# A change to a kernel

A Trainium2 kernel in raw Bass. Each change is traced through the code before it is run; then its result is given, and at the end why.

## The inputs

From the reference program:

~~~python
kernel_name = 'mk_gnn_resnorm_d4_gnn_r16_58fa3b'
~~~

The reference program's inputs, by name, type and shape:

~~~text
x: float32 [6250, 128]
src: int32 [100000]
dst: int32 [100000]
edge_weight: float32 [100000]
L0_gnn_W1: float32 [128, 128]
L0_gnn_b1: float32 [128]
L0_gnn_W2: float32 [128, 128]
L0_gnn_b2: float32 [128]
L0_gnn_W3: float32 [128, 128]
L0_gnn_b3: float32 [128]
L1_gnn_Wl: float32 [128, 128]
L1_gnn_bl: float32 [128]
L1_gnn_Wr: float32 [128, 128]
L1_gnn_br: float32 [128]
L1_gnn_We: float32 [1, 128]
L1_gnn_att: float32 [4, 32]
L1_gnn_bias: float32 [128]
L2_gnn_Wl1: float32 [128, 256]
L2_gnn_bl1: float32 [256]
L2_gnn_Wr1: float32 [128, 256]
L2_gnn_Wl2: float32 [256, 128]
L2_gnn_bl2: float32 [128]
L2_gnn_Wr2: float32 [256, 128]
L3_gnn_W1: float32 [128, 128]
L3_gnn_b1: float32 [128]
L3_gnn_W2: float32 [128, 128]
L3_gnn_b2: float32 [128]
~~~

## The kernel

This version passes the check below. Parts that the changes do not touch are left out, as marked.

~~~python
from contextlib import ExitStack
import concourse.bass as bass
from concourse import mybir
ALU = mybir.AluOpType
ACT = mybir.ActivationFunctionType
AX = mybir.AxisListType
F32 = mybir.dt.float32
I32 = mybir.dt.int32
U32 = mybir.dt.uint32
I16 = mybir.dt.int16
H16 = mybir.dt.float16
BF = mybir.dt.bfloat16
P = 128
U = 8
RING = 4
EPS = 1e-5
FAR = 1 << 20
BIG = 1e30
BU = 14
SUPER = 4
SLOTS = 15
WSLOTS = SUPER * BU + 1
HPW = 386
SWEEPS = (7, 7, 6, 6, 6, 6, 6, 6)
STRIPS = 7
TURNED = 3
def build(nc, x, src, dst, edge_weight, W1, b1, W2, b2, W3, b3, gWl, gbl, gWr, gbr, gWe, gatt, gbias,
          sWl1, sbl1, sWr1, sWl2, sbl2, sWr2, mW1, mb1, mW2, mb2, out):
    N, D = x.shape
    E = src.shape[0]
    H, HC = gatt.shape
    TILES = -(-N // P)
    CT = TILES + 1
    NC = CT * P
    CHUNKS = -(-E // P)
    VISITS = -(-(CHUNKS + TILES - 1) // (U * RING)) * U * RING
    GROUPS = VISITS // U
    ROUNDS = GROUPS // RING
    VT = -(-VISITS // P)
    COLS = -(-E // (P * 16)) * 16
    EPAD = COLS * P
    CH2 = EPAD // P
    NPAD = TILES * P
    BINS = TILES + 1
    NODES_LAST = N - (TILES - 1) * P
    TW = TILES * P
    VP = VT * P
    STEPS = COLS // U
    HALF = COLS // 2
    BLOCKS = TILES * CT
    BGROUPS = -(-(CH2 + BLOCKS - 1) // (BU * 2 * SUPER)) * 2 * SUPER
    BVIS = BGROUPS * BU
    SUPERS = BGROUPS // SUPER
    SLABS = 7
    SLAB = BVIS // SLABS
    KT = 7
    KW = CH2 // KT
    WIN = WSLOTS * P
    ADJ = BLOCKS + WSLOTS + BU
    assert D == P and CH2 == COLS and CH2 >= CHUNKS and N + P - 1 <= NC and COLS <= 2048
    assert SLAB * SLABS == BVIS and SLAB <= 512 and KW * KT == CH2 and KW <= P and STEPS % 2 == 0
    assert sum(SWEEPS) == CT and SLOTS * P <= 2048 and BVIS - CH2 >= BLOCKS
    ctx = ExitStack()
    with ctx:
        def sb(name, shape, dt=F32):
            return ctx.enter_context(nc.sbuf_tensor(name, shape, dt))
        def pb(name, shape, dt=F32):
            return ctx.enter_context(nc.psum_tensor(name, shape, dt))
        def sem(name):
            return ctx.enter_context(nc.semaphore(name))
        def dram(name, shape, dt=F32):
            return nc.dram_tensor(name, shape, dt, kind="Internal").ap()
# ... lines 73 to 76 left out
        gathered = dram("gathered", (VISITS // U * P, U * D))
        adj = dram("adj", (P, ADJ * P), H16)
        ident = sb("ident", [P, P])
        identh = sb("identh", [P, P], BF)
        ones = sb("ones", [P, P])
        lower = sb("lower", [P, P])
# ... lines 83 to 88 left out
        X = sb("X", [P, TILES, D])
        Z = sb("Z", [P, TILES, D])
        V = sb("V", [P, CT, D])
        EXT = H + H + 1
        GW = D + EXT
        EXT0 = -(-TILES * GW // 64) * 64
        QB = 2 * 7 * P
        HP0 = CT * HPW // 2
        Q1AT = -(-HP0 // 64) * 64
        RINGAT = Q1AT + QB
        BIGW = max(EXT0 + VISITS * EXT, 2 * TW, RINGAT + STRIPS * 7 * P // 2, Q1AT + CT * P // 2, WIN + P)
        big = sb("big", [P, BIGW])
        WORKW = max(CT * P + QB + 512, 4 * U * P + RING * U * GW)
        work = sb("work", [P, WORKW])
# ... lines 103 to 109 left out
        W = sb("W", [P, 15, D])
# ... lines 111 to 116 left out
        hasin = sb("hasin", [P, TILES])
        stat = sb("stat", [P, 3, TILES])
        nn = sb("nn", [P, 2, CT])
        nodei = sb("nodei", [P, CT], I32)
        cnt16 = sb("cnt16", [P, CT], H16)
        run = sb("run", [P, BINS])
        banks = pb("banks", [P, 8, 512])
        ps = banks[:, 0:4, :].rearrange("p (h b) (u f) -> p h (b u) f", h=2, f=P)
        pm = banks[:, 4:8, :].rearrange("p (h b) n -> p h (b n)", h=2)
        bh = [banks[:, 4 * h:4 * h + 4, :].rearrange("p b n -> p (b n)") for h in range(2)]
        s_const = sem("s_const")
        s_chain = sem("s_chain")
        s_go = sem("s_go")
        s_pe = sem("s_pe")
        s_ev = [sem("s_ev0"), sem("s_ev1")]
        s_edges = sem("s_edges")
        s_tail = sem("s_tail")
        s_list = sem("s_list")
        s_first = sem("s_first")
        s_rows = sem("s_rows")
        s_tv = sem("s_tv")
        s_xin = sem("s_xin")
        s_w = sem("s_w")
        s_chalf = sem("s_chalf")
        s_coh = sem("s_coh")
        s_cmm = sem("s_cmm")
        s_cols = sem("s_cols")
        s_root = sem("s_root")
        s_lane = sem("s_lane")
        s_soh = sem("s_soh")
        s_smm = sem("s_smm")
        s_sorted = sem("s_sorted")
        s_visits = sem("s_visits")
        s_boh = sem("s_boh")
        s_bmm = sem("s_bmm")
        s_bev = sem("s_bev")
        s_flush = sem("s_flush")
        s_strip = [sem(f"s_strip{j}") for j in range(STRIPS)]
        s_used = sem("s_used")
        s_bank = sem("s_bank")
        s_oc = sem("s_oc")
        s_q = sem("s_q")
        s_src = sem("s_src")
        s_hi = sem("s_hi")
        s_rest = sem("s_rest")
        s_mid = sem("s_mid")
        s_hp = sem("s_hp")
        s_turned = [sem(f"s_turned{j}") for j in range(TURNED)]
        s_xcol = [sem(f"s_xcol{j}") for j in range(8)]
        s_up = sem("s_up")
        s_tab = sem("s_tab")
        s_mean = sem("s_mean")
        s_square = sem("s_square")
        s_staged = sem("s_staged")
        s_pass = sem("s_pass")
        s_gath = [sem(f"s_gath{j}") for j in range(RING)]
        s_store = [sem(f"s_store{j}") for j in range(RING)]
        s_back = [sem(f"s_back{j}") for j in range(RING)]
        s_xlback = sem("s_xlback")
        s_oh = sem("s_oh")
        s_mm = sem("s_mm")
        s_add = sem("s_add")
        s_oT = sem("s_oT")
        s_oTc = sem("s_oTc")
        s_p1 = sem("s_p1")
        s_exp = sem("s_exp")
        s_msgs = sem("s_msgs")
        s_out = sem("s_out")
        block = ctx.enter_context(nc.Block())
        Zf, Vf = [t[:, :, :].rearrange("p t f -> p (t f)") for t in (Z, V)]
        Zi, Vi, bigi = Zf.bitcast(I32), Vf.bitcast(I32), big[:, :].bitcast(I32)
        half = lambda a, n: a.bitcast(H16)[:, 0:n]
        hi_src, chi, clo, flagp = [half(big[:, k * HALF:(k + 1) * HALF], COLS) for k in range(4)]
        lane16, pay1, pay2, chunk16 = [half(big[:, k * HALF:(k + 1) * HALF], COLS) for k in range(4, 8)]
        at = 8 * HALF
        iota8 = big[:, at:at + P * U // 2].bitcast(H16).rearrange("p (n u) -> p n u", u=U)
        at += P * U // 2
        chunkf, chunk_no = big[:, at:at + COLS], big[:, at + COLS:at + 2 * COLS]
        at += 2 * COLS
        assert at <= TW
        dst_far, src_any, src_far = [bigi[:, TW + k * COLS:TW + (k + 1) * COLS] for k in range(3)]
        w_row = big[:, TW + 3 * COLS:TW + 4 * COLS]
        tz = [Zf[:, k * COLS:(k + 1) * COLS] for k in range(8)]
        tzi = [Zi[:, k * COLS:(k + 1) * COLS] for k in range(8)]
# ... lines 201 to 210 left out
        cvi = lst[:, 32:32 + VT].bitcast(I32)
        workh = work[:, :].bitcast(H16)
        ohl = workh[:, 0:2 * P * U].rearrange("p (b n u) -> p b n u", b=2, u=U)
        ohh = workh[:, 2 * P * U:2 * P * U + 4 * CT * U].rearrange("p (b n u) -> p b n u", b=2, u=U)
        col_ps = banks[:, 0, 0:2 * CT]
        Q16 = Vf[:, 0:TILES * P].bitcast(H16).rearrange("p (a t n) -> p a t n", a=2, n=P)
        lanes = workh[:, 0:2 * P * U].rearrange("p (b n u) -> p b n u", b=2, u=U)
        scat = workh[:, 2 * P * U:6 * P * U].rearrange("p (b a n u) -> p b a n u", b=2, a=2, u=U)
        chunks = Vf[:, 0:U * COLS].bitcast(H16).rearrange("p (b u c) -> p b u c", b=2, u=U)
        sorted1, sorted2 = [banks[:, 2 * a:2 * a + 2, 0:HALF] for a in range(2)]
        two = lambda a: a.rearrange("p (b c) -> p b c", b=2)
        IOTAV = 4096
        iota_v = work[:, IOTAV:IOTAV + BVIS // 2].bitcast(I16)
        at = IOTAV + BVIS // 2
        iotab = work[:, at:at + P * BU // 2].bitcast(H16).rearrange("p (n u) -> p n u", u=BU)
        at += P * BU // 2
        runs = work[:, at:at + 16]
        runsi = runs.bitcast(I32)
        at += 16
        over_run, in_run = [half(work[:, at + k * HALF:at + (k + 1) * HALF], COLS) for k in range(2)]
        at += 2 * HALF
        lane_run = half(work[:, at:at + P // 2], P)
        ones16 = half(work[:, at + P // 2:at + P], P)
        keyc = work[:, at + P:at + P + KT]
        at += P + 8
        assert at <= WORKW and 2 * P * BU * 2 // 2 <= IOTAV and BVIS + 1 <= IOTAV
        deltas = [Vf[:, k * KT * P // 2:(k + 1) * KT * P // 2].bitcast(BF if k == 0 else H16).rearrange("p (t f) -> p t f", f=P) for k in range(3)]
        above = big[:, 0:KT * BVIS // 2].bitcast(H16).rearrange("p (t v) -> p t v", t=KT)
        marks = Zf[:, 0:BVIS].bitcast(H16).rearrange("p (a v) -> p a v", a=2)
        VC = 3 * KT * P // 2
        trow = work[0:1, 0:BVIS + 1]
        control_i = Vi[0:1, VC:VC + BGROUPS * (BU + 2)]
        control = control_i.rearrange("p (g u) -> p g u", u=BU + 2)
        starts = Zf[0:1, BVIS:BVIS + BGROUPS]
        at = VC + BGROUPS * (BU + 2)
        flush_i = Vi[0:1, at:at + SUPERS]
        assert at + SUPERS <= CT * D
        hots = workh[:, 0:2 * 2 * P * BU].rearrange("p (b a n u) -> p b a n u", b=2, a=2, u=BU)
        win = big[:, 0:WIN + P].bitcast(H16)
        hp = big[:, 0:HP0].bitcast(BF).rearrange("p (t c) -> p t c", c=HPW)
        parts = [hp[:, :, a * D:(a + 1) * D] for a in range(3)]
        OC = work[:, 0:CT * P].rearrange("p (t f) -> p t f", f=P)
        OCf = work[:, 0:CT * P]
        qbuf = [a.rearrange("p (a t n) -> p a t n", a=2, n=P) for a in (work[:, CT * P:CT * P + QB], big[:, Q1AT:Q1AT + QB])]
        strips = big[:, RINGAT:RINGAT + STRIPS * 7 * P // 2].bitcast(H16).rearrange("p (j c) -> p j c", j=STRIPS)
        turned = [a.bitcast(H16).rearrange("p (t c) -> p t c", c=P)
                  for a in (work[:, 0:CT * P // 2], work[:, CT * P // 2:CT * P], big[:, Q1AT:Q1AT + CT * P // 2])]
        hidden = [big[:, 0:TW], big[:, TW:2 * TW]]
        hid = [a.rearrange("p (t f) -> p t f", f=D) for a in hidden]
        Y = big[:, TW:2 * TW].rearrange("p (t f) -> p t f", f=D)
        accG = big[:, 0:TILES * GW]
        ext = big[:, EXT0:EXT0 + VISITS * EXT].rearrange("p (v a) -> p v a", a=EXT)
        diag = work[:, 0:2 * U * P].rearrange("p (b u f) -> p b u f", b=2, f=P)
        rows_of = work[:, 2 * U * P:2 * U * P + RING * U * GW].rearrange("p (j u f) -> p j u f", j=RING, f=GW)
        oh = work[:, 2 * U * P + RING * U * GW:4 * U * P + RING * U * GW].rearrange("p (b u f) -> p b u f", b=2, f=P)
        msg = rows_of[:, :, :, 0:D]
        def gsum(h, u):
            return banks[:, 4 * h + u // 3, (u % 3) * GW:(u % 3 + 1) * GW]
        msgf = work[:, 2 * U * P:2 * U * P + RING * U * GW]
        sc_a, sc_b = [Zf[:, k * U * D:(k + 1) * U * D].rearrange("p (u f) -> p u f", f=D) for k in range(2)]
        C5 = H + 1
        A5 = Zf[:, 0:C5 * VP].rearrange("p (c g e) -> p c g e", c=C5, g=VT)
        F5 = big[:, 0:C5 * VP].rearrange("p (c g e) -> p c g e", c=C5, g=VT)
        keyR, penF, penB, lastR = [msgf[:, k * VP:(k + 1) * VP].rearrange("p (g e) -> p g e", g=VT) for k in range(4)]
        ohf = oh.rearrange("p b u f -> p (b u f)")
        ends = msgf[:, 4 * VP:4 * VP + 5 * VT * C5].rearrange("p (q g c) -> p q g c", q=5, g=VT)
        backs = msgf[:, 4 * VP + 256:4 * VP + 256 + 3 * VT * C5].rearrange("p (q g c) -> p q g c", q=3, g=VT)
        lastT = ohf[:, 0:VP]
        tmpR = ohf[:, VP:2 * VP].rearrange("p (g e) -> p g e", g=VT)
        diagf = diag.rearrange("p b u f -> p (b u f)")
        rowbuf = [Zf[0:C5, C5 * VP:(C5 + 1) * VP], Zf[0:C5, (C5 + 1) * VP:(C5 + 2) * VP],
                  big[0:C5, C5 * VP:(C5 + 1) * VP], big[0:C5, (C5 + 1) * VP:(C5 + 2) * VP],
                  diagf[0:C5, 0:VP], diagf[0:C5, VP:2 * VP]]
        crow = [rowbuf[4], rowbuf[2], rowbuf[3]]
        small = [msgf[:, k * TILES * H:(k + 1) * TILES * H].rearrange("p (t h) -> p t h", h=H) for k in range(6)]
        c12 = msgf[:, 0:2 * TILES * H]
        selfT = big[:, EXT0:EXT0 + TW].rearrange("p (t f) -> p t f", f=D)
        def pmv(h, n=7):
            return pm[:, h, 0:n * P].rearrange("p (t f) -> p t f", f=P)
        BT = 7
        NB = TILES // BT
        assert NB * BT == TILES
        HC_N = -(-TW // 512)
        chunk_of_batch = lambda n: -(-(n + 1) * BT * P // 512) - 1
        HIDDEN = []
# ... lines 296 to 299 left out
        def staggered(first, second):
            names = []
            for n in range(NB + 1):
                names += [f"{first} {n}"] * (n < NB) + [f"{second} {n - 1}"] * (n > 0)
            return names
        ORDER = ["broadcast A", "tvA", "relA", "idxA", "weights", "degrees", "turn mW", "bins", "run", "sources"]
        ORDER += [f"deltas {a}" for a in range(3)] + ["keys"] + [f"visits {q}" for q in range(SLABS)]
# ... lines 307 to 316 left out
        BATCH = {name: n for n, name in enumerate(ORDER)}
        GO = ["sources", "firsts A", "cvA", "tvT A", "rows A", "counted columns", "degrees", "counts", "runs", "run masks", "deltas",
              "keys", "above", "controls", "carry sources", "carries", "largest", "shifted", "self shifted", "nodes"]
        def go(name):
            return GO.index(name) + 1
        UP = ["x1", "x_l", "x2", "x3", "h3", "x4"]
        TABLES = ["x_l", "x3", "h3"]
        def up(name, n=NB - 1):
            return UP.index(name) * NB + n + 1
        def stored(name):
            return (TABLES.index(name) + 1) * NB * 16
        SPLITS = [NB] * 5 + [NB + 1] * 2
        def split_no(k, n):
            return sum(SPLITS[:k]) + n
        def split_tiles(n):
            return slice(n * BT, min((n + 1) * BT, CT))
        PASSES = 5
        FIRST = [sum(SWEEPS[:w]) for w in range(len(SWEEPS))]
        def strip_no(k, w, s):
            return (k * len(SWEEPS) + w) * TILES + s
        def tile_no(k, t):
            return k * CT + t if k < PASSES else PASSES * CT + (k - PASSES) * TILES + t
        def registers(engine, row, first, n, most):
            return nc.values_load_multi_w_load_instructions(
                row[0:1, bass.ds(first, n)], engines=[engine], min_val=0, max_val=most,
                skip_runtime_bounds_check_because="the row was made from sums that the shapes bound")[1]
        EDGES = 16 * 5
        CONSTS = 16
        ADD0 = 4 * U
        FULL = E // COLS
        def tail_row(engine, to, of, s):
            engine.dma_start(to[FULL:FULL + 1, 0:E - FULL * COLS],
                             of[FULL * COLS:E].rearrange("(p c) -> p c", p=1)).then_inc(s, 16)
        @block.sync
        def _(sp):
# ... lines 352 to 381 left out
            for m in range(SUPERS):
                (to,) = registers(mybir.EngineType.SP, flush_i, m, 1, (ADJ - WSLOTS) * P)
                sp.wait_ge(s_bev, (m + 1) * SUPER + 2)
                sp.wait_ge(s_flush, 16 * (m + 2))
                sp.dma_start(adj[:, bass.ds(to, WIN)], win[:, m % 2 * WIN:(m % 2 + 1) * WIN]).then_inc(s_flush, 16)
            sp.wait_ge(s_flush, 16 * (SUPERS + 2))
            def dense_strips(k):
                for w, tiles in enumerate(SWEEPS):
                    for s in range(TILES):
                        n = strip_no(k, w, s)
                        m = n - STRIPS
                        if m >= 0:
                            if m % TILES == TILES - 1:
                                sp.wait_ge(s_bank, tile_no(m // TILES // len(SWEEPS), sum(SWEEPS[:m // TILES % len(SWEEPS) + 1]) - 1) + 1)
                            else:
                                sp.wait_ge(s_used, m + 1 - (m + 1) // TILES)
                        c = s * NC + FIRST[w] * P
                        sp.dma_start(strips[:, n % STRIPS, 0:tiles * P], adj[:, c:c + tiles * P]).then_inc(s_strip[n % STRIPS], 16)
            def rows_out(name, buf):
                k = TABLES.index(name)
                for n in range(NB):
                    sp.wait_ge(s_up, up(name, n))
                    sp.dma_start(tab[k][n * BT * P:(n + 1) * BT * P, :].rearrange("(t p) f -> p t f", p=P),
                                 buf[:, n * BT:(n + 1) * BT, :]).then_inc(s_tab, 16)
# ... lines 406 to 408 left out
            with sp.Fori(0, ROUNDS) as i:
                for j in range(RING):
                    sp.wait_ge(s_gath[j], i * (16 * U) + 16 * U)
                    sp.dma_start(gathered[bass.ds(i * (RING * P) + j * P, P), :].rearrange("p (u f) -> p u f", u=U), msg[:, j, :, :]).then_inc(s_store[j], 16)
            sp.wait_ge(s_add, U * GROUPS + ADD0)
            sp.dma_start(Z[:, :, :], tab[0].rearrange("(t p) f -> p t f", p=P)).then_inc(s_xlback, 16)
            sp.wait_ge(s_go, go("shifted"))
            def read_back(a, z):
                with sp.Fori(a, z) as i:
                    for j in range(RING):
                        sp.wait_ge(s_mm, i * RING + (GROUPS + j + 1))
                        sp.dma_start(msg[:, j, :, :], gathered[bass.ds(i * (RING * P) + j * P, P), :].rearrange("p (u f) -> p u f", u=U)).then_inc(s_back[j], 16)
            read_back(0, ROUNDS // 2)
            sp.dma_start(Z[:, :, :], tab[0].rearrange("(t p) f -> p t f", p=P)).then_inc(s_xlback, 16)
# ... lines 423 to 428 left out
            def turned_tiles(r):
                for s in range(TILES):
                    n = r * TILES + s
                    if n >= TURNED:
                        sp.wait_ge(s_bank, tile_no(PASSES + (n - TURNED) // TILES, (n - TURNED) % TILES) + 1)
                    sp.dma_start_transpose(out=turned[n % TURNED], in_=adj[:, s * NC:(s + 1) * NC]).then_inc(s_turned[n % TURNED], 16)
# ... lines 435 to 446 left out
        def _(pool):
# ... lines 448 to 457 left out
            pool.iota(iota_i, pattern=[[1, P]], base=0, channel_multiplier=0).then_inc(s_const, 1)
            pool.iota(chunk_no, pattern=[[1, COLS]], base=0, channel_multiplier=0, allow_small_or_imprecise_dtypes=True).then_inc(s_const, 1)
            pool.iota(vcol_i[:, :], pattern=[[P, VT]], base=0, channel_multiplier=1).then_inc(s_const, 1)
            pool.iota(pcol[:, :], pattern=[[1, 2]], base=0, channel_multiplier=1, allow_small_or_imprecise_dtypes=True).then_inc(s_const, 1)
            pool.iota(iota_v, pattern=[[1, BVIS]], base=1, channel_multiplier=0).then_inc(s_const, 1)
            pool.wait_ge(s_const, 13)
            pool.affine_select(out=ident[:, :], in_=ident[:, :], compare_op=ALU.not_equal, fill=1.0, base=0,
                               pattern=[[-1, P]], channel_multiplier=1).then_inc(s_const, 1)
            pool.wait_ge(s_const, 14)
            pool.tensor_copy(identh[:, :], ident[:, :]).then_inc(s_const, 1)
            pool.affine_select(out=lower[:, :], in_=ones[:, :], compare_op=ALU.is_ge, fill=0.0, base=-1,
                               pattern=[[1, P]], channel_multiplier=-1).then_inc(s_const, 1)
            pool.wait_ge(s_go, go("cvA"))
            for g in range(VT):
                for a, of in enumerate((edge_key, edge_oth, edge_w)):
                    to = rows if a == 2 else rowsi
                    pool.indirect_dma_start(to[:, g, a, :], None, of[:, :],
                                            bass.IndirectOffsetOnAxis(ap=cvi[:, g:g + 1].bitcast(U32), axis=0)).then_inc(s_rows, 16)
            with pool.Fori(0, ROUNDS) as i:
                for j in range(RING):
                    pool.wait_ge(s_staged, i * RING + (j + 1))
                    pool.sem_inc(s_pass, 1)
                    for u in range(U):
                        pool.indirect_dma_start(msg[:, j, u, :], None, tab[0][:, :],
                                                bass.IndirectOffsetOnAxis(ap=stage[:, j * U + u:j * U + u + 1].bitcast(U32), axis=0)).then_inc(s_gath[j], 16)
            def column_rows(r):
                pool.wait_ge(s_tab, stored(("x3", "h3")[r]))
                pool.wait_ge(s_pe, BATCH[f"unmap 4 {NB - 1}" if r == 0 else f"mean 0 {NB - 1}"] + 1)
                for t in range(CT):
                    pool.indirect_dma_start(V[:, t, :], None, tab[1 + r][:, :],
                                            bass.IndirectOffsetOnAxis(ap=nodei[:, t:t + 1].bitcast(U32), axis=0)).then_inc(s_xcol[t // BT], 16)
            for r in range(2):
                column_rows(r)
        @block.scalar
        def _(act):
            def root(milestone, of):
                act.wait_ge(s_go, go(milestone))
                act.activation(of, of, ACT.Sqrt).then_inc(s_root, 1)
            def roots(m):
                for n in range(NB):
                    act.wait_ge(s_mean, m * NB + n + 1)
                    for t in range(n * BT, (n + 1) * BT):
                        last = act.activation(X[:, t, :], Z[:, t, :], ACT.Square, bias=stat[:, 0, t:t + 1], accum_out=stat[:, 1, t:t + 1])
                    last.then_inc(s_square, 1)
                    act.wait_ge(s_square, m * NB + n + 1)
                    part = stat[:, 1, n * BT:(n + 1) * BT]
                    act.activation(part, part, ACT.Sqrt, bias=epsb[:, :], scale=1.0 / D).then_inc(s_root, 1)
            def evacuate(name, to, n=7):
                b = BATCH[name]
                act.wait_ge(s_pe, b + 1)
                act.copy(to, pmv(b % 2, n)).then_inc(s_ev[b % 2], 1)
            def high(k, n, of, relu):
                q = split_no(k, n)
                tiles = split_tiles(n)
                if k < PASSES:
                    act.wait_ge(s_src, q + 1)
                else:
                    act.wait_ge(s_xcol[n], 16 * (tiles.stop - tiles.start) * (k - PASSES + 1))
                act.activation(parts[0][:, tiles, :], of[:, tiles, :], ACT.Relu if relu else ACT.Copy).then_inc(s_hi, 1)
            def middle(k, n):
                q = split_no(k, n)
                tiles = split_tiles(n)
                act.wait_ge(s_rest, q + 1)
                act.copy(parts[1][:, tiles, :], V[:, tiles, :]).then_inc(s_mid, 1)
            def split(k, of, relu=False, before=lambda n: None):
                for n in range(SPLITS[k] + 1):
                    if n < SPLITS[k]:
                        before(n)
                        high(k, n, of, relu)
                    if n:
                        middle(k, n - 1)
            batch_of = lambda buf, n: buf[:, n * BT:(n + 1) * BT, :]
            act.wait_ge(s_const, 3)
            tail_row(act, dst_far, dst, s_edges)
            tail_row(act, w_row, edge_weight, s_edges)
            root("degrees", dinv[:, :])
            act.wait_ge(s_go, go("controls"))
            for g in range(BGROUPS):
                (to,) = registers(mybir.EngineType.Activation, control_i, g * (BU + 2) + BU + 1, 1, 2 * WIN - SLOTS * P)
                if g % SUPER == 0:
                    act.wait_ge(s_flush, 16 * (g // SUPER + 1))
                act.wait_ge(s_bmm, g + 3)
                act.copy(win[:, bass.ds(to, SLOTS * P)], bh[g % 2][:, 0:SLOTS * P]).then_inc(s_bev, 1)
            act.wait_ge(s_flush, 16 * (SUPERS + 2))
            split(0, Z)
            for k in range(3):
                evacuate(f"unmap {k} 0", batch_of(V, 0))
                evacuate(f"unmap {k} 1", batch_of(V, 1))
                def more(n):
                    if n + 2 < NB:
                        evacuate(f"unmap {k} {n + 2}", batch_of(V, n + 2))
                if k < 2:
                    for n in range(NB + 1):
                        if n < NB:
                            high(k + 1, n, Z, True)
                            more(n)
                        if n:
                            middle(k + 1, n - 1)
                else:
                    for n in range(NB):
                        more(n)
            roots(0)
            for n in range(NB):
                evacuate(f"turn X1 {n}", batch_of(Y, n))
            act.wait_ge(s_tab, stored("x_l"))
            with act.Fori(0, ROUNDS) as i:
                for j in range(RING):
                    act.wait_ge(s_add, i * (RING * U) + (U * (j - RING + 1) + ADD0))
                    act.copy(stage[:, j * U:(j + 1) * U], idxA[:, bass.ds(i * (RING * U) + j * U, U)]).then_inc(s_staged, 1)
                    act.wait_ge(s_oT, i * RING + (j + 1))
                    act.copy(diag[:, j % 2, :, :], pm[:, j % 2, :].rearrange("p (u f) -> p u f", f=P)).then_inc(s_oTc, 1)
            act.wait_ge(s_go, go("shifted"))
            act.activation(ext[:, :, 0:H], ext[:, :, 0:H], ACT.Exp).then_inc(s_exp, 1)
            act.wait_ge(s_go, go("self shifted"))
            act.activation(c12, c12, ACT.Exp).then_inc(s_exp, 1)
            roots(1)
            split(3, X)
            for n in range(NB):
                evacuate(f"turn X {n}", batch_of(Z, n))
# ... lines 577 to 594 left out
        def _(pe):
            pe.sem_inc(s_mm, RING)
            pe.sem_inc(s_cmm, 2)
            pe.sem_inc(s_smm, 2)
            pe.sem_inc(s_bmm, 2)
            pe.sem_inc(s_bev, 2)
            pe.wait_ge(s_const, CONSTS)
            def room(b):
                if b >= 2:
                    pe.wait_ge(s_ev[b % 2], (b - 2) // 2 + 1)
            def quiet(name):
                for h in range(2):
                    pe.wait_ge(s_ev[h], (BATCH[name] + 1 - h) // 2)
            def turn(name, sources):
                b = BATCH[name]
                room(b)
                for i, m in enumerate(sources):
                    last = pe.transpose(pm[0:m.shape[1], b % 2, i * P:i * P + m.shape[0]], m, ident[0:m.shape[0], 0:m.shape[0]])
                last.then_inc(s_pe, 1)
            def turns(name, of, ready=None):
                for n in range(NB):
                    if ready:
                        pe.wait_ge(s_up, up(ready, n))
                    turn(f"{name} {n}", [of(t) for t in range(n * BT, (n + 1) * BT)])
            def products(b, pairs):
                room(b)
                for i, ab in enumerate(pairs):
                    for n, (lhsT, rhs) in enumerate(ab):
                        last = pe.matmul(pm[:, b % 2, i * P:(i + 1) * P], lhsT, rhs, start=(n == 0), stop=(n == len(ab) - 1))
                last.then_inc(s_pe, 1)
            def product(name, n, pairs_of):
                products(BATCH[name], [pairs_of(t) for t in range(n * BT, (n + 1) * BT)])
            def clear(out):
                return pe.matmul(out, identh[:, :], win[:, 2 * WIN:2 * WIN + 1], start=True, stop=False, skip_group_check=True)
            b = BATCH["broadcast A"]
            pe.wait_ge(s_go, go("firsts A"))
            room(b)
            pe.matmul(pm[:, b % 2, 0:512], ones[0:1, :], firsts[:, 0:512], start=True, stop=True)
            pe.matmul(pm[:, b % 2, 512:COLS], ones[0:1, :], firsts[:, 512:COLS], start=True, stop=True).then_inc(s_pe, 1)
            pe.wait_ge(s_go, go("cvA"))
            turn("tvA", [tvc])
            pe.matmul(col_ps, zeros[:, :], zeros[:, 0:2 * CT], start=True, stop=False, skip_group_check=True)
            with pe.Fori(0, STEPS // 2) as i:
                for h in range(2):
                    pe.wait_ge(s_coh, i * 2 + (h + 1))
                    for u in range(U):
                        last = pe.matmul(col_ps, ohl[:, h, :, u], ohh[:, h, :, u], start=False, stop=False, skip_group_check=True)
                    last.then_inc(s_cmm, 1)
            pe.matmul(col_ps, zeros[:, :], zeros[:, 0:2 * CT], start=False, stop=True, skip_group_check=True).then_inc(s_cols, 1)
            pe.wait_ge(s_go, go("rows A"))
            turn("relA", [relR[:, g, :] for g in range(VT)])
# ... lines 646 to 650 left out
            for t in range(TILES):
                pe.matmul(pm[:, b % 2, t:t + 1], Q16[:, 0, t, :], cnt16[:, t:t + 1], start=True, stop=False)
                last = pe.matmul(pm[:, b % 2, t:t + 1], Q16[:, 1, t, :], cnt16[:, t + 1:t + 2], start=False, stop=True)
            last.then_inc(s_pe, 1)
            pe.wait_ge(s_w, 16 * 23)
# ... lines 656 to 658 left out
            room(b)
            pe.matmul(pm[:, b % 2, 0:BINS], lower[:, :], cnt, start=True, stop=True)
            pe.matmul(pm[:, b % 2, 512:512 + BINS], ones[:, :], cnt, start=True, stop=True).then_inc(s_pe, 1)
            pe.wait_ge(s_go, go("runs"))
            turn("run", [run[:, :]])
            for c in range(4):
                pe.matmul(banks[:, c, 0:HALF], zeros[:, :], chunk_no[:, 0:HALF], start=True, stop=False, skip_group_check=True)
            with pe.Fori(0, STEPS // 2) as i:
                for h in range(2):
                    pe.wait_ge(s_soh, i * 2 + (h + 1))
                    for u in range(U):
                        for a in range(2):
                            for c in range(2):
                                last = pe.matmul(banks[:, 2 * a + c, 0:HALF], scat[:, h, a, :, u], chunks[:, h, u, c * HALF:(c + 1) * HALF],
                                                 start=False, stop=False, skip_group_check=True)
                    last.then_inc(s_smm, 1)
            for c in range(4):
                last = pe.matmul(banks[:, c, 0:1], zeros[:, :], zeros[:, 0:1], start=False, stop=True, skip_group_check=True)
            last.then_inc(s_sorted, 1)
            b = BATCH["sources"]
            pe.wait_ge(s_go, go("run masks"))
            room(b)
            for c in range(2):
                to = pm[:, b % 2, c * 512:c * 512 + HALF]
                pe.matmul(to, ones16[0:BINS, :], over_run[0:BINS, c * HALF:(c + 1) * HALF], start=True, stop=False)
                last = pe.matmul(to, lane_run[0:BINS, :], in_run[0:BINS, c * HALF:(c + 1) * HALF], start=False, stop=True)
            last.then_inc(s_pe, 1)
            pe.wait_ge(s_go, go("deltas"))
            for a, d in enumerate((tz[4], tz[5], tz[6])):
                turn(f"deltas {a}", [d[:, t * KW:(t + 1) * KW] for t in range(KT)])
            pe.wait_ge(s_go, go("keys"))
            turn("keys", [tz[3][0:1, t * KW:(t + 1) * KW] for t in range(KT)])
            pe.wait_ge(s_go, go("above"))
            for q in range(SLABS):
                b = BATCH[f"visits {q}"]
                room(b)
                for to, of in ((pm[:, b % 2, 0:SLAB], (deltas[0], deltas[1])), (pm[:, b % 2, 512:512 + SLAB], (deltas[2],))):
                    for a, d in enumerate(of):
                        for t in range(KT):
                            pe.matmul(to, d[0:KW, t, :], above[0:KW, t, q * SLAB:(q + 1) * SLAB],
                                      start=(a == 0 and t == 0), stop=(a == len(of) - 1 and t == KT - 1))
                for t in range(KT):
                    last = pe.matmul(banks[0:1, b % 2, 0:SLAB], ones16[0:KW, 0:1], above[0:KW, t, q * SLAB:(q + 1) * SLAB],
                                     start=(t == 0), stop=(t == KT - 1))
                last.then_inc(s_pe, 1)
            pe.wait_ge(s_go, go("controls"))
            def group_registers(g):
                at = g * (BU + 2)
                return (registers(mybir.EngineType.PE, control_i, at, BU, (SLOTS - 1) * P)
                        + registers(mybir.EngineType.PE, control_i, at + BU, 1, 2 * WIN))
            group = group_registers(0)
            for g in range(BGROUPS):
                h = g % 2
                pe.wait_ge(s_bev, g + 1)
                pe.wait_ge(s_boh, g + 1)
                for c in range(4):
                    clear(bh[h][:, c * 512:c * 512 + 1])
                for u in range(BU):
                    pe.matmul(bh[h][:, bass.ds(group[u], P)], hots[:, h, 1, :, u], hots[:, h, 0, :, u], start=False, stop=False, skip_group_check=True)
                of = group[BU]
                if g + 1 < BGROUPS:
                    group = group_registers(g + 1)
                pe.wait_ge(s_bev, g + 2)
                pe.matmul(bh[h][:, 0:P], identh[:, :], win[:, bass.ds(of, P)], start=False, stop=True, skip_group_check=True).then_inc(s_bmm, 1)
            pe.wait_ge(s_bev, BGROUPS + 2)
            def dense(k, split, first):
                quiet(first)
                for w, tiles in enumerate(SWEEPS):
                    for s in range(TILES):
                        n = strip_no(k, w, s)
                        if w == 0 and s % BT == 0:
                            pe.wait_ge(s_hp, split_no(split, s // BT) + 1)
                        pe.wait_ge(s_strip[n % STRIPS], 16 * (n // STRIPS + 1))
                        for i in range(tiles):
                            tile = tile_no(k, FIRST[w] + i)
                            if s == 0 and tile >= 8:
                                pe.wait_ge(s_oc, tile - 7)
                            last = pe.matmul(banks[:, tile % 8, 0:3 * D], strips[:, n % STRIPS, i * P:(i + 1) * P], hp[:, s, 0:3 * D],
                                             start=(s == 0), stop=(s == TILES - 1))
                            if s == TILES - 1:
                                last.then_inc(s_bank, 1)
                        if s < TILES - 1:
                            last.then_inc(s_used, 1)
                pe.wait_ge(s_oc, tile_no(k, CT - 1) + 1)
            uses = [0]
            def unmap(name, n, pairs_of):
                pe.wait_ge(s_q, uses[0] + 1)
                q = qbuf[uses[0] % 2]
                uses[0] += 1
                products(BATCH[name], [pairs_of(n * BT + i, q[:, 0, i, :], q[:, 1, i, :]) for i in range(BT)])
            def evacuated(name):
                b = BATCH[name]
                pe.wait_ge(s_ev[b % 2], b // 2 + 1)
            for k in range(3):
                dense(k, k, f"unmap {k} 0")
                for n in range(NB + 1):
                    if n < NB:
                        unmap(f"unmap {k} {n}", n, lambda t, q0, q1: [(OC[:, t, :], q0), (OC[:, t + 1, :], q1)] + [(a[:, t, :], identh[:, :]) for a in parts])
                    if n:
                        evacuated(f"unmap {k} {n - 1}")
# ... lines 759 to 766 left out
            with pe.Fori(0, ROUNDS) as i:
                for j in range(RING):
# ... lines 769 to 771 left out
                    last.then_inc(s_oT, 1)
                    tiles = registers(mybir.EngineType.PE, tiles_row, i * (RING * U) + j * U, U, TILES - 1)
                    pe.wait_ge(s_oTc, i * RING + (j + 1))
                    pe.wait_ge(s_add, i * (RING * U) + (j * U + ADD0 - U))
                    for u, t in enumerate(tiles):
                        last = pe.matmul(ps[:, j % 2, u, :], diag[:, j % 2, u, :], Vf[:, bass.ds(t * P, P)], start=True, stop=True)
                    last.then_inc(s_mm, 1)
            pe.wait_ge(s_add, U * GROUPS + ADD0)
# ... lines 780 to 794 left out
            with pe.Fori(0, ROUNDS) as i:
                for j in range(RING):
# ... lines 797 to 799 left out
                    for u in range(U):
                        last = pe.matmul(gsum(j % 2, u), oh[:, j % 2, u, :], rows_of[:, j, u, :], start=True, stop=True)
                    last.then_inc(s_mm, 1)
            pe.wait_ge(s_add, U * GROUPS * 2 + ADD0)
# ... lines 804 to 813 left out
            for step in HIDDEN:
                b = BATCH[step]
                if step[0] == "h":
                    c, a = map(int, step.split()[1:])
                    w = min(512, TW - c * 512)
                    room(b)
                    pe.matmul(pm[:, b % 2, 0:w], W[:, 5 + a, :], Vf[:, c * 512:c * 512 + w], start=True, stop=False)
                    pe.matmul(pm[:, b % 2, 0:w], W[:, 7 + a, :], Zf[:, c * 512:c * 512 + w], start=False, stop=True).then_inc(s_pe, 1)
                else:
                    n = int(step.split()[1])
# ... lines 824 to 852 left out
        def _(dve):
            n_chain = [0]
            n_go = [0]
            def link(ins):
                n_chain[0] += 1
                ins.then_inc(s_chain, 1)
                dve.wait_ge(s_chain, n_chain[0])
            def reached(name):
                n_go[0] += 1
                assert go(name) == n_go[0], name
                dve.sem_inc(s_go, 1)
            n_up = [0]
            def arose(name, n):
                n_up[0] += 1
                assert up(name, n) == n_up[0], name
                dve.sem_inc(s_up, 1)
            def wide(a, n=D):
                return a.rearrange("p (t o) -> p t o", o=1).to_broadcast([P, a.shape[1], n])
            def over(a, n=TILES):
                return a.rearrange("p (o f) -> p o f", o=1).to_broadcast([P, n, a.shape[1]])
            def evac(name, of):
                b = BATCH[name]
                dve.wait_ge(s_pe, b + 1)
                of(pmv(b % 2))
                dve.sem_inc(s_ev[b % 2], 1)
            def evacs(name, of):
                for n in range(NB):
                    evac(f"{name} {n}", lambda s: of(n, s))
# ... lines 881 to 885 left out
            link(dve.tensor_copy(iota8, iota_f[:, :].rearrange("p (n o) -> p n o", o=1).to_broadcast([P, P, U])))
            link(dve.tensor_copy(iotab, iota_f[:, :].rearrange("p (n o) -> p n o", o=1).to_broadcast([P, P, BU])))
            dve.wait_ge(s_edges, EDGES)
            dve.wait_ge(s_tail, 16)
# ... lines 890 to 932 left out
            with dve.Fori(0, STEPS // 2) as i:
                for h in range(2):
                    first = bass.ds(i * (2 * U) + h * U, U)
                    dve.wait_ge(s_cmm, i * 2 + (h + 1))
                    dve.tensor_tensor(ohh[:, h, 0:CT, :], iota8[:, 0:CT, :], wide8(chi, first, CT), ALU.is_equal).then_inc(s_chalf, 1)
# ... lines 938 to 998 left out
            def row_of_run(s):
                link(dve.tensor_copy(runs[0:BINS, 0:1], s[0:BINS, 0, 0:1]))
# ... lines 1001 to 1009 left out
            with dve.Fori(0, STEPS // 2) as i:
                for h in range(2):
                    first = bass.ds(i * (2 * U) + h * U, U)
                    dve.wait_ge(s_smm, i * 2 + (h + 1))
                    dve.tensor_tensor(lanes[:, h, :, :], iota8, wide8(lane16, first, P), ALU.is_equal).then_inc(s_lane, 1)
                    for u in range(U):
                        dve.tensor_scalar(chunks[:, h, u, :], chunk16, chunkf[:, bass.ds(i * (2 * U) + (h * U + u), 1)], None, ALU.is_equal)
                    dve.wait_ge(s_lane, i * 2 + (h + 1))
                    dve.tensor_tensor(scat[:, h, 0, :, :], lanes[:, h, :, :], wide8(pay1, first, P), ALU.mult)
# ... lines 1019 to 1059 left out
            for q in range(SLABS):
# ... lines 1061 to 1068 left out
                dve.sem_inc(s_ev[b % 2], 1)
            firsts_of = trow[:, 0:BVIS].rearrange("p (g u) -> p g u", u=BU)[:, :, 0]
            tops = trow[:, 0:BVIS].rearrange("p (s m) -> p s m", m=BU * SUPER)[:, :, 0]
            slots = control[:, :, 0:BU]
            link(dve.tensor_tensor(slots, trow[:, 1:BVIS + 1].rearrange("p (g u) -> p g u", u=BU),
                                   firsts_of.rearrange("p (g o) -> p g o", o=1).to_broadcast([1, BGROUPS, BU]), ALU.subtract))
            link(dve.tensor_scalar(slots, slots, 7, None, ALU.logical_shift_left))
            link(dve.tensor_tensor(starts.rearrange("p (s m) -> p s m", m=SUPER), firsts_of.rearrange("p (s m) -> p s m", m=SUPER),
                                   tops.rearrange("p (s o) -> p s o", o=1).to_broadcast([1, SUPERS, SUPER]), ALU.subtract))
            link(dve.tensor_scalar(starts, starts, float(P), None, ALU.mult))
            odd = starts.rearrange("p (a m) -> p a m", m=2 * SUPER)[:, :, SUPER:2 * SUPER]
            link(dve.tensor_scalar(odd, odd, float(WIN), None, ALU.add))
            for a in range(2):
                link(dve.tensor_copy(control[:, :, BU + a], starts))
            by_super = control_i.rearrange("p (s m) -> p s m", m=SUPER * (BU + 2))[:, :, BU]
            moved = Zf[0:1, BVIS + BGROUPS:BVIS + BGROUPS + SUPERS]
            link(dve.tensor_tensor(moved[:, 1:SUPERS], tops[:, 1:SUPERS], tops[:, 0:SUPERS - 1], ALU.subtract))
            link(dve.tensor_scalar(moved[:, 1:SUPERS], moved[:, 1:SUPERS], float(P), None, ALU.mult))
            link(dve.tensor_scalar(moved[:, 2:SUPERS:2], moved[:, 2:SUPERS:2], float(WIN), None, ALU.add))
            link(dve.memset(moved[:, 0:1], float(2 * WIN)))
            link(dve.tensor_copy(by_super, moved))
            link(dve.tensor_scalar(moved, tops, float(P), None, ALU.mult))
            link(dve.tensor_copy(flush_i, moved))
            link(dve.memset(big[:, 0:WIN + P // 2], 0.0))
            for h in range(2):
                link(dve.memset(bh[h], 0.0))
            reached("controls")
            for g in range(BGROUPS):
                dve.wait_ge(s_bmm, g + 1)
                seen = marks[:, :, g * BU:(g + 1) * BU]
                dve.tensor_tensor(hots[:, g % 2, :, :, :], iotab.rearrange("p (o n) u -> p o n u", o=1).to_broadcast([P, 2, P, BU]),
                                  seen.rearrange("p a (o u) -> p a o u", o=1).to_broadcast([P, 2, P, BU]), ALU.is_equal).then_inc(s_boh, 1)
            dve.wait_ge(s_bmm, BGROUPS + 2)
            n_q = [0]
            def fill(n):
                link_q = dve.tensor_tensor(qbuf[n_q[0] % 2], iota_f[:, :].rearrange("p (a t n) -> p a t n", a=1, t=1).to_broadcast([P, 2, BT, P]),
                                           nn[:, :, n * BT:(n + 1) * BT].rearrange("p a (t o) -> p a t o", o=1).to_broadcast([P, 2, BT, P]), ALU.is_equal)
                link_q.then_inc(s_q, 1)
                n_q[0] += 1
            def rest(k, n, of, floor):
                q = split_no(k, n)
                tiles = split_tiles(n)
                dve.wait_ge(s_hi, q + 1)
                if floor:
                    last = dve.scalar_tensor_tensor(out=V[:, tiles, :], in0=of[:, tiles, :], scalar=0.0, in1=parts[0][:, tiles, :], op0=ALU.max, op1=ALU.subtract)
                else:
                    last = dve.tensor_tensor(V[:, tiles, :], of[:, tiles, :], parts[0][:, tiles, :], ALU.subtract)
                last.then_inc(s_rest, 1)
            def low(k, n):
                q = split_no(k, n)
                tiles = split_tiles(n)
                dve.wait_ge(s_mid, q + 1)
                dve.tensor_tensor(parts[2][:, tiles, :], V[:, tiles, :], parts[1][:, tiles, :], ALU.subtract).then_inc(s_hp, 1)
            def split(k, of, floor=False, before=None):
                for n in range(SPLITS[k] + 2):
                    if before and n < SPLITS[k]:
                        before(n)
                    if 0 < n <= SPLITS[k]:
                        rest(k, n - 1, of, floor)
                    if n > 1:
                        low(k, n - 2)
            def three(a):
                return a.rearrange("p (a f) -> p f a", a=3)
            def column_sums(k):
                for t in range(CT):
                    tile = tile_no(k, t)
                    dve.wait_ge(s_bank, tile + 1)
                    dve.tensor_reduce(OC[:, t, :], three(banks[:, tile % 8, 0:3 * D]), AX.X, ALU.add).then_inc(s_oc, 1)
            def scale_add(out, sums, scale, add, n):
                for i in range(BT):
                    t = n * BT + i
                    last = dve.scalar_tensor_tensor(out=out[:, t, :], in0=sums[:, i, :], scalar=scale[:, t:t + 1], in1=add(t), op0=ALU.mult, op1=ALU.add)
                link(last)
# ... lines 1142 to 1160 left out
            def scaled(n):
                link(dve.tensor_tensor(batch_of(Z, n), batch_of(X, n), wide(dinv[:, n * BT:(n + 1) * BT]), ALU.mult))
                dve.sem_inc(s_src, 1)
# ... lines 1164 to 1173 left out
                def gcn(n):
                    if n + 2 < NB:
                        dve.wait_ge(s_pe, BATCH[f"unmap {k} {n}"] + 1)
                        fill(n + 2)
                    evac(f"gcn {k} {n}", lambda s: scale_add(Z, s, dinv2 if k < 2 else dinv, lambda t: Z[:, t, :], n))
                if k < 2:
                    def before(n):
                        gcn(n)
                        dve.sem_inc(s_src, 1)
# ... lines 1183 to 1185 left out
            def x_l(n, s):
                link(dve.tensor_tensor(batch_of(Z, n), s, over(brow[:, 6, :], BT), ALU.add))
                arose("x_l", n)
# ... lines 1189 to 1191 left out
            def onehot(rel, first, j, at):
                dve.wait_ge(s_mm, at)
                dve.tensor_tensor(oh[:, j % 2, :, :], over(iota_f[:, 0:P], U),
                                  rel[:, first].rearrange("p (u o) -> p u o", o=1).to_broadcast([P, U, P]),
                                  ALU.is_equal).then_inc(s_oh, 1)
            dve.wait_ge(s_tab, stored("x_l"))
            onehot(relA, slice(0, U), 0, RING)
            with dve.Fori(0, ROUNDS) as i:
                for j in range(RING):
# ... lines 1201 to 1214 left out
                    dve.wait_ge(s_p1, at + 5)
                    dve.tensor_reduce(ext[:, bass.ds(g8 + j * U, U), 0:H], sc_a.rearrange("p u (h c) -> p u h c", h=H), AX.X, ALU.add).then_inc(s_p1, 1)
                    dve.wait_ge(s_p1, at + 6)
                    dve.wait_ge(s_store[j], i * 16 + 16)
# ... lines 1219 to 1222 left out
            def masks(s):
                link(dve.tensor_scalar(tmpR, s, 0.0, None, ALU.is_ge))
                link(dve.scalar_tensor_tensor(out=tmpR, in0=s, scalar=P - 0.5, in1=tmpR, op0=ALU.is_le, op1=ALU.mult))
                link(dve.scalar_tensor_tensor(out=keyR, in0=s, scalar=1.0, in1=tmpR, op0=ALU.add, op1=ALU.mult))
                link(dve.tensor_scalar(keyR, keyR, -1.0, None, ALU.add))
                link(dve.tensor_scalar(tmpR, tmpR, -1.0, BIG, ALU.add, ALU.mult))
# ... lines 1229 to 1237 left out
            VL = VISITS - (VT - 1) * P
            def scores_rows(h):
                def of(s):
                    link(dve.tensor_tensor(A5[:, h, 0:VT - 1, :], s[:, 0:VT - 1, :], tmpR[:, 0:VT - 1, :], ALU.add))
                    link(dve.tensor_tensor(A5[0:VL, h, VT - 1, :], s[0:VL, VT - 1, :], tmpR[0:VL, VT - 1, :], ALU.add))
                return of
# ... lines 1244 to 1292 left out
                def shift(s):
                    m = s.rearrange("p g e -> p (g e)")[:, 0:VISITS]
                    link(dve.tensor_tensor(ext[:, :, H + c], m, lastT[:, 0:VISITS], ALU.mult))
                    if c < H:
                        link(dve.tensor_tensor(ext[:, :, c], ext[:, :, c], m, ALU.subtract))
# ... lines 1298 to 1303 left out
            def matrices(first, n, j, u0):
                return dve.tensor_tensor(oh[:, j % 2, u0:u0 + n, :], over(iota_f[:, 0:P], n),
                                         relA[:, first].rearrange("p (u o) -> p u o", o=1).to_broadcast([P, n, P]), ALU.is_equal)
            def weigh(first, n, j, u0):
                m = msg[:, j, u0:u0 + n, :].rearrange("p u (h c) -> p u h c", h=H)
                w = ext[:, first, 0:H].rearrange("p u (h o) -> p u h o", o=1).to_broadcast([P, n, H, HC])
                dve.tensor_copy(rows_of[:, j, u0:u0 + n, D:GW], ext[:, first, :])
                return dve.tensor_tensor(m, m, w, ALU.mult)
# ... lines 1312 to 1390 left out
            def sage(n):
                evac(f"unmap 4 {n}", lambda s: scale_add(Z, s, degin, lambda t: Z[:, t, :], n))
                if n + 2 < NB:
                    fill(n + 2)
            layer_norm(2, "x3", sage)
            link(dve.memset(hp[:, :, 3 * D:3 * D + 1], 1.0))
            def mean(r, n):
                evac(f"mean {r} {n}", lambda s: scale_add(Z, s, degout, lambda t: brow[:, 4 + r, :], n))
                z = batch_of(Z, n)
                if r == 0:
                    link(dve.tensor_scalar(z, z, 0.0, None, ALU.max))
                else:
                    link(dve.scalar_tensor_tensor(out=z, in0=z, scalar=0.0, in1=batch_of(X, n), op0=ALU.max, op1=ALU.add))
# ... lines 1404 to 1421 left out
_INS = ["x", "src", "dst", "edge_weight", "L0_gnn_W1", "L0_gnn_b1", "L0_gnn_W2", "L0_gnn_b2", "L0_gnn_W3", "L0_gnn_b3",
# ... lines 1423 to 1425 left out
def kernel(**inputs):
# ... lines 1427 to 1432 left out
    for name in _INS:
        a = _np.ascontiguousarray(inputs[name])
        arrays[f"in_{name}_dram"] = a
        args.append(nc.dram_tensor(f"in_{name}_dram", a.shape, _mybir.dt.from_np(a.dtype), kind="ExternalInput").ap())
    shape = inputs["x"].shape
    args.append(nc.dram_tensor("out_0_dram", shape, _mybir.dt.float32, kind="ExternalOutput").ap())
# ... lines 1439 to 1442 left out
~~~

## The check

Each version is built for the chip and then run in the instruction-level simulator with its race detector on. The run must end, and the outputs must be finite and agree with the reference within bounds. A version can fail by a data race, a semaphore race, a deadlock, NaN or inf, wrong values, a read of memory that it has not written, or a refusal by the build. The simulator fills memory that was never written with NaN and refuses most reads of bytes that still belong to an earlier tile.

## Change 1, to the kernel above

~~~diff
--- before.py
+++ after.py
@@ -150,6 +150,7 @@
         s_boh = sem("s_boh")
         s_bmm = sem("s_bmm")
         s_bev = sem("s_bev")
+        s_carried = sem("s_carried")
         s_flush = sem("s_flush")
         s_strip = [sem(f"s_strip{j}") for j in range(STRIPS)]
         s_used = sem("s_used")
@@ -247,6 +248,7 @@
         assert at + SUPERS <= CT * D
         hots = workh[:, 0:2 * 2 * P * BU].rearrange("p (b a n u) -> p b a n u", b=2, a=2, u=BU)
         win = big[:, 0:WIN + P].bitcast(H16)
+        carried = big[:, WIN + P:WIN + 2 * P].bitcast(H16).rearrange("p (b n) -> p b n", b=2)
         hp = big[:, 0:HP0].bitcast(BF).rearrange("p (t c) -> p t c", c=HPW)
         parts = [hp[:, :, a * D:(a + 1) * D] for a in range(3)]
         OC = work[:, 0:CT * P].rearrange("p (t f) -> p t f", f=P)
@@ -533,10 +535,12 @@
             root("degrees", dinv[:, :])
             act.wait_ge(s_go, go("controls"))
             for g in range(BGROUPS):
+                (of,) = registers(mybir.EngineType.Activation, control_i, g * (BU + 2) + BU - 1, 1, (SLOTS - 1) * P)
                 (to,) = registers(mybir.EngineType.Activation, control_i, g * (BU + 2) + BU + 1, 1, 2 * WIN - SLOTS * P)
                 if g % SUPER == 0:
                     act.wait_ge(s_flush, 16 * (g // SUPER + 1))
                 act.wait_ge(s_bmm, g + 3)
+                act.copy(carried[:, g % 2, :], bh[g % 2][:, bass.ds(of, P)]).then_inc(s_carried, 1)
                 act.copy(win[:, bass.ds(to, SLOTS * P)], bh[g % 2][:, 0:SLOTS * P]).then_inc(s_bev, 1)
             act.wait_ge(s_flush, 16 * (SUPERS + 2))
             split(0, Z)
@@ -702,11 +706,7 @@
                                      start=(t == 0), stop=(t == KT - 1))
                 last.then_inc(s_pe, 1)
             pe.wait_ge(s_go, go("controls"))
-            def group_registers(g):
-                at = g * (BU + 2)
-                return (registers(mybir.EngineType.PE, control_i, at, BU, (SLOTS - 1) * P)
-                        + registers(mybir.EngineType.PE, control_i, at + BU, 1, 2 * WIN))
-            group = group_registers(0)
+            group = registers(mybir.EngineType.PE, control_i, 0, BU, (SLOTS - 1) * P)
             for g in range(BGROUPS):
                 h = g % 2
                 pe.wait_ge(s_bev, g + 1)
@@ -714,12 +714,13 @@
                 for c in range(4):
                     clear(bh[h][:, c * 512:c * 512 + 1])
                 for u in range(BU):
-                    pe.matmul(bh[h][:, bass.ds(group[u], P)], hots[:, h, 1, :, u], hots[:, h, 0, :, u], start=False, stop=False, skip_group_check=True)
-                of = group[BU]
+                    last = pe.matmul(bh[h][:, bass.ds(group[u], P)], hots[:, h, 1, :, u], hots[:, h, 0, :, u], start=False, stop=False, skip_group_check=True)
                 if g + 1 < BGROUPS:
-                    group = group_registers(g + 1)
-                pe.wait_ge(s_bev, g + 2)
-                pe.matmul(bh[h][:, 0:P], identh[:, :], win[:, bass.ds(of, P)], start=False, stop=True, skip_group_check=True).then_inc(s_bmm, 1)
+                    group = registers(mybir.EngineType.PE, control_i, (g + 1) * (BU + 2), BU, (SLOTS - 1) * P)
+                if g:
+                    pe.wait_ge(s_carried, g)
+                    last = pe.matmul(bh[h][:, 0:P], identh[:, :], carried[:, (g - 1) % 2, :], start=False, stop=True, skip_group_check=True)
+                last.then_inc(s_bmm, 1)
             pe.wait_ge(s_bev, BGROUPS + 2)
             def dense(k, split, first):
                 quiet(first)
~~~

### Trace

1. The diff, hunk by hunk.
 - A new semaphore, `s_carried`.
 - A new view `carried = big[:, WIN + P:WIN + 2 * P]` as fp16, two slots of 128 columns.
 - ScalarE loop: a second register `of` from `control_i` column BU-1, and a copy of `bh[g % 2][:, of:of+P]` into `carried[:, g % 2, :]`, incrementing `s_carried`, before the `win` copy.
 - TensorE: the register load drops column BU. `group_registers` is gone.
 - TensorE: `wait_ge(s_bev, g + 2)` and the carry matmul from `win` go. For g>0 there is `wait_ge(s_carried, g)` and a matmul from `carried[:, (g-1)%2]`. For g=0 there is no carry, and `last` is the final visit matmul.

2. Is column BU-1 the right slot to carry? `slots` is `trow[1:BVIS+1]` minus `firsts_of`, shifted left by 7, so control[g][BU-1] = (trow[(g+1)*BU] - trow[g*BU]) * 128. Group g+1 measures slots from trow[(g+1)*BU], so its slot 0 is exactly the block at that offset in group g. With BU = 14, group 0 ends at trow[14]; group 1 starts there. At g=3 to 4, the old `by_super` value pointed at the same block in the other window; the new copy needs no window address. The carry is taken after group g's own carry was added, so a block that spans several groups keeps its whole sum. Both paths round to fp16 once per group. The index closes.

3. Is group 0 right without a carry? The old one read offset 2*WIN, where `memset(big[:, 0:WIN + P // 2], 0.0)` left zeros. Now slot 0 has column 0 set to zero by `clear`. The other columns are written by a visit in slot 0, or keep `memset(bh[h], 0.0)`. Both are finite and equal to the old result. The missing `stop=True` matters only to a group check: every matmul here has `skip_group_check=True`, and banks 1 to 3 of each half never received a stop. The Trainium skill's PSUM page says that last_mm has no observable effect. Closed.

4. Space and legality. sum(SWEEPS) is 50, so CT = 50, TILES = 49, TW = 6272. WIN = 57*128 = 7296, so `carried` takes big columns 7424 to 7551. BIGW is at least 2*TW = 12544, so it is in bounds. P fp32 words give 256 fp16 elements, which `b=2` splits into 128 each. ScalarE may read fp32 PSUM and write fp16 SBUF. `of` is at most 14*128 = 1792, so the slice ends at 1920 and, being a multiple of 128, stays in one bank. The matmul operands are bf16 `identh` and fp16 moving data, the same types as before.

5. Who else uses big 7424 to 7551? `win` nominally ends at 7424. `above` may reach further, but its TensorE reads feed slab results that the vector engine evacuates before `reached("controls")`, and ScalarE waits on `go("controls")`. `hp` ends at HP0 = 9650 and does overlap. Its first writes here come from `split(0, Z)`, after ScalarE's final `wait_ge(s_flush, ...)`, hence after every `s_bev`. Strips lie past RINGAT, above 9650. TensorE's last carry read is included in ScalarE's last `wait_ge(s_bmm, BGROUPS + 2)`. Closed.

6. Who writes `carried` before its read? At g=1 TensorE waits s_carried >= 1, given by ScalarE's copy for g=0 into slot 0, and it reads slot 0. At g=2 it waits for 2 and reads slot 1. At a middle g=100 it waits for 100, which is copy 99, slot 1. At the last group BGROUPS-1 it waits for BGROUPS-1, copy BGROUPS-2. Only ScalarE increments the semaphore, so no other increment can satisfy the wait.

7. Is a `carried` slot overwritten too soon? ScalarE at g waits s_bmm >= g+3. The seed is 2, so groups 0 to g are complete. The prior reader of slot g%2 is group g-1's carry matmul, so it is complete. For g=2: s_bmm >= 5 covers groups 0, 1, 2, and group 1 read slot 0. The earlier write of the slot, at g-2, was waited for by group g-1 through s_carried. Closed.

8. PSUM reuse and collisions. TensorE at g waits s_bev >= g+1, seed 2, so win copies 0 to g-2 are complete and half g%2 is free of the long read. The new PSUM read at g-2 is covered too: group g-1 waited s_carried >= g-1. While ScalarE reads half g%2, TensorE can be in group g+1 on the other four banks. Group g+2 needs s_bev >= g+3, which is copy g. No bank is shared at once. The `s_bmm` increment sits on the last matmul, and the TensorE page says that matmuls complete in program order.

9. Deadlock? TensorE g needs carried copy g-1, which needs s_bmm >= g+2, i.e. groups 0 to g-1 complete. At a super boundary ScalarE also waits for flush m-2, which SP issues after s_bev of super m-2. None of these wait on group g. No cycle.

10. What did the removed `wait_ge(s_bev, g + 2)` also order? Its read of `win` is gone, so no read is exposed. It did also chain ScalarE's copies. Copy g+1 writes `win` at a start at most 14 slots beyond copy g, while each copy spans 15 slots. The two overlap by at least one slot inside a super. Formerly group g+1's s_bmm increment implied that win copy g was complete. Now group g+1 implies carried copy g and win copy g-1 only. With g=0: win copy 1 waits s_bmm >= 4, and group 1 waited s_bev >= 2 (the seed) and s_carried >= 1. Win copy 0 and win copy 1 are thus ordered only by ScalarE's own queue.

11. Is that write-after-write dangerous? The Trainium skill's ScalarE queue is strict FIFO and its elements are pipelined; the stale cases measured on that engine and VectorE are reads after writes. No instruction here reads `win` on ScalarE. The kernel itself lets several writes on one engine be covered by the last one's increment (`last.then_inc(s_square, 1)`), which relies on in-order completion; that is not the same overlap, though. Whether the detector wants a semaphore between two overlapping writes of one engine is not stated. This stays as the open risk; by order of writes, copy 1 lands last and the values are right.

12. SP's flush still waits `s_bev >= (m + 1) * SUPER + 2`, which counts all win copies of super m, and ScalarE's window reuse still waits on `s_flush`. Both are unchanged. The final `pe.wait_ge(s_bev, BGROUPS + 2)` still stands before `dense`.

13. Weighing: addresses, counts, slot reuse and the first group all close. The riskiest new access is the `carried` read, closed by `pe.wait_ge(s_carried, g)`. The remaining doubt is the overlapping ScalarE writes of `win`, now ordered by queue alone, which would show as a data race if flagged. The forecast is a pass, with that as the main alternative.

Verdict before the run: it passes the check (chance of passing: 62 in 100).

### Result

The version failed with a data race.

~~~text
RaceCondition: Single-core race (core 0)
WRITE(big) without proper synchronization with prior op WRITE(big) which is Activation instruction #5, but this WRITE is only synchronized with Activation instructions through #4.
Prior Instruction I-5411 : ACT TensorCopy out=[dt.float16@big_set:R[Activation_tmp_5414][[29184, 128], [1, 1920]]] in=[dt.float32@banks_set:[[4096, 128], [1, 1920]]]  update:S[s_bev]++1
Current Instruction I-5430 : ACT TensorCopy out=[dt.float16@big_set:R[Activation_tmp_5433][[29184, 128], [1, 1920]]] in=[dt.float32@banks_set+2048:[[4096, 128], [1, 1920]]]  update:S[s_bev]++1
Prior Instruction Traceback:
  File
~~~

## Trying a fix

Steps 10 and 11 found this fault: the second ACT write of 1920 fp16 elements of `big_set`, I-5430, is synchronized only through Activation instruction #4, not #5, the `win` copy I-5411. ScalarE must wait on `s_bev` for copy g-1 before its `win` copy g.

~~~diff
--- before.py
+++ after.py
@@ -542,4 +542,5 @@
                 act.wait_ge(s_bmm, g + 3)
                 act.copy(carried[:, g % 2, :], bh[g % 2][:, bass.ds(of, P)]).then_inc(s_carried, 1)
+                act.wait_ge(s_bev, g + 2)
                 act.copy(win[:, bass.ds(to, SLOTS * P)], bh[g % 2][:, 0:SLOTS * P]).then_inc(s_bev, 1)
             act.wait_ge(s_flush, 16 * (SUPERS + 2))
~~~

Before copy g the semaphore holds at most the seed 2 plus g earlier copies, so the wait for g + 2 needs every one of them and cannot be met early. It waits only on finished ScalarE work and the seed, so no cycle arises, and TensorE still gets `s_carried` first. The main remaining risk is a hidden fault around `carried`, whose slot reuse closes by `s_bmm`. Chance of passing: 88 in 100.

The patched version passed the check.

The run confirms that waiting for win copy g-1 before win copy g clears the race and that no second fault was hidden behind it; it was not run on a chip. The patch cures the fault. It gives up only the overlap between consecutive `win` copies on ScalarE: the `carried` copy stands before the new wait, so the early carry stays as the change intended. No other printed place needs the same wait.

## Why change 1 failed

Two overlapping ScalarE writes to SBUF need a completed semaphore chain or an explicit drain between them; queue order does not supply it. That queue order does not suffice comes from the message. Before the change, `pe.wait_ge(s_bev, g + 2)` stood before group g's `s_bmm` increment, so ScalarE's `act.wait_ge(s_bmm, g + 3)` reached back to win copy g-1.

The Trainium skill's PSUM page calls the ScalarE queue strict FIFO, and its ScalarE page says that back-to-back ACTIVATEs overlap. That does not settle two overlapping writes, so harm on a chip is unclear and was not tried.

The trace in hindsight. Step 10 found the lost chain and the overlapping pair. Step 11 went wrong by treating that pair as a mere open risk: "by order of writes, copy 1 lands last". This takes queue order as enough for two overlapping writes. It also leaned on `last.then_inc(s_square, 1)`, while granting that this is not the same overlap: the covered writes go to different tiles and columns, so that precedent does not show that two overlapping writes may go without a wait between them.

The removed wait was the only link from win copy g-1 to win copy g inside a super, and the printed code showed it. The kernel also waits on ScalarE's own work elsewhere, as in `act.wait_ge(s_square, m * NB + n + 1)` before it reads `stat`, though that is a read after a write. Step 13 kept the overlap as the main alternative but should have ranked it first, since no semaphore supplies the missing order. The slot reuse and bank counts in steps 6 to 8 hold, and the patched version leaves them as they are.

To carry over. When a cross-engine wait is removed because its read moved, list the same-engine accesses it ordered through the round trip. Treat overlapping SBUF writes of one compute engine as a reported race unless a completed semaphore chain or an explicit drain orders them, whatever the queue order. TensorE's matmuls from one row tile into one PSUM bank are another case: this kernel's visit matmuls follow `clear` with no wait between them, and the patched version passes.
